# Re-pacing the projection, value, output-projection and post-attention chain steps inside the attention phase's issue order

A Trainium2 kernel in raw Bass, reviewed for correctness before it was run.

## The reference

~~~python
import numpy as np
import jax
import jax.numpy as jnp
def _softmax(x, axis=-1):
    return jax.nn.softmax(x, axis=axis)
def _gelu(x):
    return jax.nn.gelu(x, approximate=True)
def _silu(x):
    return jax.nn.silu(x)
def _sigmoid(x):
    return jax.nn.sigmoid(x)
def _layernorm(x, axis=-1, eps=1e-05):
    m = jnp.mean(x, axis=axis, keepdims=True)
    v = jnp.var(x, axis=axis, keepdims=True)
    return (x - m) / jnp.sqrt(v + eps)
def _scatter_add(tgt, idx, src, axis=0):
    return tgt.at[idx].add(src)
def _segment_sum(src, seg, n):
    return jax.ops.segment_sum(src, seg, n)
kernel_name = 'mk_cond_resid_d4_seqx_r4_2487bc'
def setup_inputs(seed: int=0):
    np.random.seed(seed)
    _w = jnp.asarray
    def _rec_inputs():
        import jax
        import jax.numpy as jnp
        _rk = jax.random.key(seed)
        x = -0.0002928 + 1 * jax.random.normal(jax.random.fold_in(_rk, 1), (8, 512, 256), jnp.float32)
        _lenS = 512 - jax.random.randint(jax.random.fold_in(_rk, 7), (8,), 0, max(1, 512 // 4) + 1, jnp.int32)
        _lenS2 = 512 - jax.random.randint(jax.random.fold_in(_rk, 8), (8,), 0, max(1, 512 // 4) + 1, jnp.int32)
        cond_256 = -0.106481 + 1.03144 * jax.random.normal(jax.random.fold_in(_rk, 12), (8, 64), jnp.float32)
        cond_64 = 0.0223021 + 1.01123 * jax.random.normal(jax.random.fold_in(_rk, 13), (8, 64), jnp.float32)
        _validS = jnp.arange(512)[None, :] < _lenS[:, None]
        _validS2 = jnp.arange(512)[None, :] < _lenS2[:, None]
        _causal = jnp.tril(jnp.ones((512, 512), dtype=bool))
        mask_SxS_bk1 = jnp.broadcast_to(_validS[0:1, :], (512, 512))
        return (x, cond_256, cond_64, mask_SxS_bk1)
    x, cond_256, cond_64, mask_SxS_bk1 = _rec_inputs()
    def _L0_cond_setup():
        import jax, jax.numpy as jnp
        import numpy as np
        EPS = 1e-06
        key = jax.random.key(seed)
        ks = jax.random.split(key, 8)
        B, S, E, C = (2, 512, 256, 64)
        x = jax.random.normal(ks[0], (B, S, E), dtype=jnp.float32)
        mask = jnp.triu(jnp.ones((S, S), dtype=bool), k=1)
        conditioning = jax.random.normal(ks[1], (B, C), dtype=jnp.float32)
        sc = 1.0 / np.sqrt(E)
        Wq = jax.random.normal(ks[2], (E, E), dtype=jnp.float32) * sc
        Wk = jax.random.normal(ks[3], (E, E), dtype=jnp.float32) * sc
        Wv = jax.random.normal(ks[4], (E, E), dtype=jnp.float32) * sc
        Wo = jax.random.normal(ks[5], (E, E), dtype=jnp.float32) * sc
        rms_scale = jnp.ones((E,), dtype=jnp.float32)
        Wc = jax.random.normal(ks[6], (2 * E, C), dtype=jnp.float32) * 0.02
        bc = jax.random.normal(ks[7], (2 * E,), dtype=jnp.float32) * 0.02
        return {'x': x, 'mask': mask, 'conditioning': conditioning, 'Wq': Wq, 'Wk': Wk, 'Wv': Wv, 'Wo': Wo, 'rms_scale': rms_scale, 'Wc': Wc, 'bc': bc}
    _L0_cond_all = _L0_cond_setup()
    _L0_cond_in = {k: v for k, v in _L0_cond_all.items() if k in ('Wq', 'Wk', 'Wv', 'Wo', 'rms_scale', 'Wc', 'bc')}
    del _L0_cond_all
    def _L1_cond_setup():
        import jax, jax.numpy as jnp
        import numpy as np
        TOP_K = 2
        EPS = 1e-06
        B, S, H, G, E, M = (2, 512, 256, 64, 8, 512)
        key = jax.random.key(seed)
        ks = jax.random.split(key, 16)
        s_h = 1.0 / np.sqrt(H)
        s_g = 1.0 / np.sqrt(G)
        s_m = 1.0 / np.sqrt(M)
        return {'x': jax.random.normal(ks[0], (B, S, H), jnp.float32), 'genre_embed': jax.random.normal(ks[1], (B, 1, G), jnp.float32), 'rms_w': jnp.ones((H,), jnp.float32), 'wg_W': jax.random.normal(ks[2], (H, E), jnp.float32) * s_h, 'wg_b': jnp.zeros((E,), jnp.float32), 'gg_W': jax.random.normal(ks[3], (G, E), jnp.float32) * s_g, 'gg_b': jnp.zeros((E,), jnp.float32), 'W1': jax.random.normal(ks[4], (E, H, M), jnp.float32) * s_h, 'b1': jnp.zeros((E, M), jnp.float32), 'W2': jax.random.normal(ks[5], (E, M, M), jnp.float32) * s_m, 'b2': jnp.zeros((E, M), jnp.float32), 'W3': jax.random.normal(ks[6], (E, M, H), jnp.float32) * s_m, 'b3': jnp.zeros((E, H), jnp.float32)}
    _L1_cond_all = _L1_cond_setup()
    _L1_cond_in = {k: v for k, v in _L1_cond_all.items() if k in ('rms_w', 'wg_W', 'wg_b', 'gg_W', 'gg_b', 'W1', 'b1', 'W2', 'b2', 'W3', 'b3')}
    del _L1_cond_all
    def _L2_cond_setup():
        import math
        import jax, jax.numpy as jnp
        import numpy as np
        from jax.scipy.linalg import cholesky, solve_triangular
        B, S, D, O, K, R = (4, 2048, 256, 256, 64, 64)
        def build_dct_basis(dim: int, num_bases: int) -> np.ndarray:
            num_bases = min(num_bases, dim)
            positions = np.arange(dim, dtype=np.float32)[None, :]
            modes = np.arange(num_bases, dtype=np.float32)[:, None]
            basis = np.cos(math.pi / float(dim) * (positions + 0.5) * modes)
            basis[0] = basis[0] / math.sqrt(2.0)
            basis = basis * math.sqrt(2.0 / float(dim))
            return basis.astype(np.float32)
        def _orthogonalize_mode_to_rank(raw: jnp.ndarray) -> jnp.ndarray:
            raw = raw.astype(jnp.float32)
            gram = raw.T @ raw
            eye = jnp.eye(raw.shape[1], dtype=jnp.float32)
            chol = cholesky(gram + 0.0001 * eye, lower=True)
            inv_chol = solve_triangular(chol, eye, lower=True)
            q = raw @ inv_chol.T
            signs = jnp.sign(jnp.sum(q * raw, axis=0, keepdims=True))
            signs = jnp.where(signs == 0, jnp.ones_like(signs), signs)
            return q * signs
        key = jax.random.key(seed)
        k1, k2, k3, k4, k5 = jax.random.split(key, 5)
        x = jax.random.normal(k1, (B, S, D), dtype=jnp.float32)
        spectral_coeff = jax.random.normal(k2, (B, K), dtype=jnp.float32)
        rank_coeff = jax.random.normal(k3, (B, R), dtype=jnp.float32)
        input_basis = jnp.asarray(build_dct_basis(D, K))
        diag = min(K, R)
        mode_to_rank = 0.02 * jax.random.normal(k4, (K, R), dtype=jnp.float32)
        mode_to_rank = mode_to_rank.at[:diag, :diag].add(jnp.eye(diag, dtype=jnp.float32))
        output_basis = 0.02 * jax.random.normal(k5, (R, O), dtype=jnp.float32)
        return {'x': x, 'spectral_coeff': spectral_coeff, 'rank_coeff': rank_coeff, 'input_basis': input_basis, 'mode_to_rank': mode_to_rank, 'output_basis': output_basis}
    _L2_cond_all = _L2_cond_setup()
    _L2_cond_in = {k: v for k, v in _L2_cond_all.items() if k in ('input_basis', 'mode_to_rank', 'output_basis')}
    del _L2_cond_all
    def _L3_cond_setup():
        import jax, jax.numpy as jnp
        import numpy as np
        EPS = 1e-08
        def hamilton(q1, q2):
            w1, x1, y1, z1 = (q1[..., i, :] for i in range(4))
            w2, x2, y2, z2 = (q2[..., i, :] for i in range(4))
            w = w1 * w2 - x1 * x2 - y1 * y2 - z1 * z2
            x = w1 * x2 + x1 * w2 + y1 * z2 - z1 * y2
            y = w1 * y2 - x1 * z2 + y1 * w2 + z1 * x2
            z = w1 * z2 + x1 * y2 - y1 * x2 + z1 * w2
            return jnp.stack([w, x, y, z], axis=-2)
        def _normalize(q):
            return q / jnp.sqrt(jnp.sum(q * q, axis=0, keepdims=True) + EPS)
        key = jax.random.key(seed)
        k1, k2, k3, k4 = jax.random.split(key, 4)
        B, T, d_model = (4, 1024, 256)
        quat_dim = d_model // 4
        x = jax.random.normal(k1, (B, T, d_model), dtype=jnp.float32)
        q_left = jax.random.normal(k2, (4, quat_dim), dtype=jnp.float32)
        q_right = jax.random.normal(k3, (4, quat_dim), dtype=jnp.float32)
        spectral_gate = jax.random.uniform(k4, (1, 1, 1, quat_dim), dtype=jnp.float32)
        return {'x': x, 'q_left': q_left, 'q_right': q_right, 'spectral_gate': spectral_gate}
    _L3_cond_all = _L3_cond_setup()
    _L3_cond_in = {k: v for k, v in _L3_cond_all.items() if k in ('q_right', 'spectral_gate')}
    del _L3_cond_all
    return {'x': x, 'cond_256': cond_256, 'cond_64': cond_64, 'mask_SxS_bk1': mask_SxS_bk1, 'L0_cond_Wq': _L0_cond_in['Wq'], 'L0_cond_Wk': _L0_cond_in['Wk'], 'L0_cond_Wv': _L0_cond_in['Wv'], 'L0_cond_Wo': _L0_cond_in['Wo'], 'L0_cond_rms_scale': _L0_cond_in['rms_scale'], 'L0_cond_Wc': _L0_cond_in['Wc'], 'L0_cond_bc': _L0_cond_in['bc'], 'L1_cond_rms_w': _L1_cond_in['rms_w'], 'L1_cond_wg_W': _L1_cond_in['wg_W'], 'L1_cond_wg_b': _L1_cond_in['wg_b'], 'L1_cond_gg_W': _L1_cond_in['gg_W'], 'L1_cond_gg_b': _L1_cond_in['gg_b'], 'L1_cond_W1': _L1_cond_in['W1'], 'L1_cond_b1': _L1_cond_in['b1'], 'L1_cond_W2': _L1_cond_in['W2'], 'L1_cond_b2': _L1_cond_in['b2'], 'L1_cond_W3': _L1_cond_in['W3'], 'L1_cond_b3': _L1_cond_in['b3'], 'L2_cond_input_basis': _L2_cond_in['input_basis'], 'L2_cond_mode_to_rank': _L2_cond_in['mode_to_rank'], 'L2_cond_output_basis': _L2_cond_in['output_basis'], 'L3_cond_q_right': _L3_cond_in['q_right'], 'L3_cond_spectral_gate': _L3_cond_in['spectral_gate']}
def reference(x, cond_256, cond_64, mask_SxS_bk1, L0_cond_Wq, L0_cond_Wk, L0_cond_Wv, L0_cond_Wo, L0_cond_rms_scale, L0_cond_Wc, L0_cond_bc, L1_cond_rms_w, L1_cond_wg_W, L1_cond_wg_b, L1_cond_gg_W, L1_cond_gg_b, L1_cond_W1, L1_cond_b1, L1_cond_W2, L1_cond_b2, L1_cond_W3, L1_cond_b3, L2_cond_input_basis, L2_cond_mode_to_rank, L2_cond_output_basis, L3_cond_q_right, L3_cond_spectral_gate):
    import jax
    import jax.numpy as jnp
    def _L0_cond_ref(x, mask, conditioning, Wq, Wk, Wv, Wo, rms_scale, Wc, bc):
        import jax, jax.numpy as jnp
        import numpy as np
        EPS = 1e-06
        B, S, E = x.shape
        H = 16
        D = E // H
        scale = D ** (-0.5)
        def proj(W):
            return (x @ W.T).reshape(B, S, H, D).transpose(0, 2, 1, 3)
        q, k, v = (proj(Wq), proj(Wk), proj(Wv))
        scores = jnp.einsum('bhsd,bhtd->bhst', q, k) * scale
        scores = jnp.where(mask[None, None, :, :], -jnp.inf, scores)
        attn = jax.nn.softmax(scores, axis=-1)
        out = jnp.einsum('bhst,bhtd->bhsd', attn, v)
        out = out.transpose(0, 2, 1, 3).reshape(B, S, E)
        out = out @ Wo.T
        rms = jnp.sqrt(jnp.mean(out * out, axis=-1, keepdims=True) + EPS)
        xn = out / rms * rms_scale
        mod = jax.nn.silu(conditioning) @ Wc.T + bc
        shift, sc = jnp.split(mod, 2, axis=-1)
        xn = xn * (1.0 + sc[:, None, :]) + shift[:, None, :]
        return xn
    def _L1_cond_ref(x, genre_embed, rms_w, wg_W, wg_b, gg_W, gg_b, W1, b1, W2, b2, W3, b3):
        import jax, jax.numpy as jnp
        import numpy as np
        TOP_K = 2
        EPS = 1e-06
        E = W1.shape[0]
        var = jnp.mean(x * x, axis=-1, keepdims=True)
        xn = rms_w * (x * jax.lax.rsqrt(var + EPS))
        gate = xn @ wg_W + wg_b + (genre_embed @ gg_W + gg_b)
        gate_w = jax.nn.softmax(gate, axis=-1)
        topk_w, topk_i = jax.lax.top_k(gate_w, TOP_K)
        cw = jnp.sum(jax.nn.one_hot(topk_i, E, dtype=x.dtype) * topk_w[..., None], axis=-2)
        h1 = jax.nn.relu(jnp.einsum('bsh,ehm->bsem', x, W1) + b1)
        h2 = jax.nn.relu(jnp.einsum('bsem,emn->bsen', h1, W2) + b2)
        out_e = jnp.einsum('bsen,enh->bseh', h2, W3) + b3
        return jnp.einsum('bseh,bse->bsh', out_e, cw)
    def _L2_cond_ref(x, spectral_coeff, rank_coeff, input_basis, mode_to_rank, output_basis):
        import math
        import jax, jax.numpy as jnp
        import numpy as np
        from jax.scipy.linalg import cholesky, solve_triangular
        B, S, D, O, K, R = (4, 2048, 256, 256, 64, 64)
        def build_dct_basis(dim: int, num_bases: int) -> np.ndarray:
            num_bases = min(num_bases, dim)
            positions = np.arange(dim, dtype=np.float32)[None, :]
            modes = np.arange(num_bases, dtype=np.float32)[:, None]
            basis = np.cos(math.pi / float(dim) * (positions + 0.5) * modes)
            basis[0] = basis[0] / math.sqrt(2.0)
            basis = basis * math.sqrt(2.0 / float(dim))
            return basis.astype(np.float32)
        def _orthogonalize_mode_to_rank(raw: jnp.ndarray) -> jnp.ndarray:
            raw = raw.astype(jnp.float32)
            gram = raw.T @ raw
            eye = jnp.eye(raw.shape[1], dtype=jnp.float32)
            chol = cholesky(gram + 0.0001 * eye, lower=True)
            inv_chol = solve_triangular(chol, eye, lower=True)
            q = raw @ inv_chol.T
            signs = jnp.sign(jnp.sum(q * raw, axis=0, keepdims=True))
            signs = jnp.where(signs == 0, jnp.ones_like(signs), signs)
            return q * signs
        mtr = _orthogonalize_mode_to_rank(mode_to_rank).astype(x.dtype)
        proj = jnp.einsum('bsd,kd->bsk', x, input_basis.astype(x.dtype))
        proj = proj * spectral_coeff[:, None, :]
        hidden = jnp.einsum('bsk,kr->bsr', proj, mtr)
        hidden = hidden * rank_coeff[:, None, :]
        out = jnp.einsum('bsr,ro->bso', hidden, output_basis.astype(x.dtype))
        return out
    def _L3_cond_ref(x, q_left, q_right, spectral_gate):
        import jax, jax.numpy as jnp
        import numpy as np
        EPS = 1e-08
        def hamilton(q1, q2):
            w1, x1, y1, z1 = (q1[..., i, :] for i in range(4))
            w2, x2, y2, z2 = (q2[..., i, :] for i in range(4))
            w = w1 * w2 - x1 * x2 - y1 * y2 - z1 * z2
            x = w1 * x2 + x1 * w2 + y1 * z2 - z1 * y2
            y = w1 * y2 - x1 * z2 + y1 * w2 + z1 * x2
            z = w1 * z2 + x1 * y2 - y1 * x2 + z1 * w2
            return jnp.stack([w, x, y, z], axis=-2)
        def _normalize(q):
            return q / jnp.sqrt(jnp.sum(q * q, axis=0, keepdims=True) + EPS)
        B, T, d_model = x.shape
        quat_dim = d_model // 4
        x_quat = x.reshape(B, T, 4, quat_dim)
        x_spectral = jnp.fft.fft(x_quat, axis=1)
        x_filtered = jnp.fft.ifft(x_spectral * spectral_gate, axis=1).real.astype(x.dtype)
        q_left_n = _normalize(q_left)
        q_right_n = _normalize(q_right)
        conj_sign = jnp.array([1.0, -1.0, -1.0, -1.0], dtype=x.dtype)[:, None]
        q_right_conj = q_right_n * conj_sign
        x_right = hamilton(x_filtered, q_right_conj)
        x_rotated = hamilton(q_left_n, x_right)
        return x_rotated.reshape(B, T, d_model)
    x = x + _L0_cond_ref(x, mask_SxS_bk1, cond_256, L0_cond_Wq, L0_cond_Wk, L0_cond_Wv, L0_cond_Wo, L0_cond_rms_scale, L0_cond_Wc, L0_cond_bc)
    x = x + _L1_cond_ref(x, cond_256[:, None, :], L1_cond_rms_w, L1_cond_wg_W, L1_cond_wg_b, L1_cond_gg_W, L1_cond_gg_b, L1_cond_W1, L1_cond_b1, L1_cond_W2, L1_cond_b2, L1_cond_W3, L1_cond_b3)
    x = x + _L2_cond_ref(x, cond_256, cond_64, L2_cond_input_basis, L2_cond_mode_to_rank, L2_cond_output_basis)
    x = x + _L3_cond_ref(x, cond_256, L3_cond_q_right, L3_cond_spectral_gate)
    return x
_drawn_inputs = setup_inputs
def setup_inputs(seed=0):
    import zlib
    import numpy as np
    out = dict(_drawn_inputs(seed))
    spreads = {'L0_cond_rms_scale': (1.0, 0.2),
     'L1_cond_rms_w': (1.0, 0.2),
     'L1_cond_wg_b': (0.0, 0.1),
     'L1_cond_gg_b': (0.0, 0.1),
     'L1_cond_b1': (0.0, 0.484),
     'L1_cond_b2': (0.0, 0.337),
     'L1_cond_b3': (0.0, 0.1)}
    factors = {}
    for name, (base, spread) in spreads.items():
        noise = np.random.default_rng([zlib.crc32(name.encode()), seed]).standard_normal(out[name].shape)
        drawn = base * np.exp(spread * noise) if base else spread * noise
        out[name] = jnp.asarray(drawn.astype(out[name].dtype))
    for name, factor in factors.items():
        out[name] = (out[name] * factor).astype(out[name].dtype)
    return out
~~~

## The kernel before

This version passed the check below.

Parts that the change does not touch are left out, as marked.

~~~python
import struct
import numpy as np
from contextlib import ExitStack
import concourse.bass as bass
import concourse.mybir as mybir
F32 = mybir.dt.float32
F32R = mybir.dt.float32r
BF16 = mybir.dt.bfloat16
U8 = mybir.dt.uint8
I32 = mybir.dt.int32
U32 = mybir.dt.uint32
ALU = mybir.AluOpType
ACT = mybir.ActivationFunctionType
AX = mybir.AxisListType
P = 128
B, S, E = 8, 512, 256
H = 16
D = E // H
C = 64
NX = 8
M = 512
KT = E // P
ST = S // P
NT = B * ST
GH = 4
NG = H // GH
GROUPS = B * NG
PARTS = 3
FIRST_SENDS = ((0, 2, 4), (1, 3), (5,)), ((1,), (), (4,))
FIRST_KEY_SENDS = ((0, 0),), ((5, 0), (2, 1), (3, 1))
FIRST_PROJECTS = range(2, 6)
PAIRS = [(0, 0), (1, 0), (0, 1), (1, 1), (0, 2), (2, 0)]
KQ = len(PAIRS) * D
ROW_PAIRS = 4
KR = ROW_PAIRS * D
ROW_HEADS = (0, 2, 1, 3)
RING = (0, 1, 2, 3, 4, 6, 7)
SEED_AHEAD = 3
STACK_STEPS = 3
MASKED = -7.0 * 2.0 ** 125
TWO_MINUS_ONES = struct.unpack("<f", struct.pack("<I", 0xBF80BF80))[0]
SHIFTS = 2
FLOOR = -1.0e38
TW = 256
TT = TW // P
TOPK = 2
NTILES = B * S * TOPK // TW + NX - 1
REGION = B * S + TW
NULL_ROW = NX * REGION
LOST_ROW = NULL_ROW + TW
RW = E + 2
KB = 64
BETA = 3
HT = M // P
CW = 512
NS, NL, NY, ROWS_FIRST = 7, 4, 3, 5
QD = E // 4
W_COLS = ((0, KT * M), (KT * M, (KT + HT) * M), ((KT + HT) * M, (KT + HT) * M + HT * E))
W_ALL = W_COLS[2][1]
B_ALL = 2 * HT + E
CHUNKS = NX * W_ALL // CW
CHUNK_BUFFERS = 3
WARM = 12
MATRIX_PAUSE = 0
KNOWN = B - 2
EARLY = (KNOWN * S * TOPK - NX * (TW - 1)) // TW
LATE = NTILES - EARLY
assert EARLY % 2 == 0
HALVES = EARLY // 2, (LATE + 1) // 2
TABLE_PARTS = 5
class Signal:
    def __init__(self, sem, events, step=1):
        self.sem, self.value, n = sem, {}, 0
        for event in events:
            n += step
            self.value[event] = n
    def at(self, event):
        return self.sem, self.value[event]
class Count:
    def __init__(self, sem, stages):
        self.sem, self.value, self.n, total = sem, {}, 0, 0
        for stage, steps in stages:
            total += steps
            self.value[stage] = total
    def at(self, stage, before=0):
        return self.sem, self.value[stage] - before
class Queue:
    def __init__(self, engine):
        self.engine, self.seen = engine, {}
    def wait_ge(self, sem, value):
        if value > self.seen.get(sem.name, 0):
            self.seen[sem.name] = value
            self.engine.wait_ge(sem, value)
def slot_of(h):
    g, hh = divmod(h, GH)
    return hh // 2 * (H // 2) + g * (GH // 2) + hh % 2
def pair_rows(half, r):
    if r < ROW_PAIRS:
        first, step = half * KR + r, ROW_PAIRS
    else:
        first, step = (KR, KR // 2)[half] + r - ROW_PAIRS, len(PAIRS) - ROW_PAIRS
    return slice(first, first + (D - 1) * step + 1, step)
def shift_rows_of(half):
    return slice(0, SHIFTS) if half else slice(KQ, KQ + SHIFTS)
def chain(b, out):
    apart = 2 if b == B - 1 else 1
    if b == 0:
        out.append(("shift_rows", b))
    for st in range(ST):
        yield
        out.append(("square_o", b, st))
    out.append(("residual", b))
    for _ in range({KNOWN - 1: 11, KNOWN: 16, B - 1: 6}.get(b, 8)):
        yield
    for st in range(ST):
        out.append(("scale", b, st))
        yield
    out.append(("normalised", b))
    for _ in range({KNOWN - 1: 3, B - 1: 10}.get(b, 5)):
        yield
    out.append(("keep", b))
    for k in range(KT):
        yield
        out.append(("turn_x1", b, k))
    for st in range(ST):
        out.append(("square_x1", b, st))
        yield
    out.append(("root_x1", b))
    for _ in range(4):
        yield
    out.append(("gate", b))
    yield
    out.append(("logits", b))
    for _ in range(7 if b == B - 1 else 2):
        yield
    for step in ("gate_max", "gate_exp", "gate_norm"):
        out.append((step, b))
        for _ in range(1 if step == "gate_exp" else apart):
            yield
    for k in range(TOPK):
        out.append(("pick", b, k))
        for _ in range(apart):
            yield
        out.append(("picked", b, k))
        if k == 0:
            for _ in range(apart):
                yield
    out.append(("count", b))
    if b + 1 < B:
        out.append(("shift_rows", b + 1))
    for _ in range(4 if b == KNOWN - 1 else 6):
        yield
    out.append(("place", b))
    yield
    out.append(("ranks", b))
    if b == B - 1:
        out.append(("pads",))
    tables = [("table", int(b == B - 1), part) for part in range(TABLE_PARTS)] if b in (KNOWN - 1, B - 1) else []
    out.append(("slot", b, 0))
    for _ in range(2):
        yield
        out.extend(tables[:1])
        del tables[:1]
    for k in range(TOPK):
        out.append(("index", b, k))
        if k + 1 < TOPK:
            out.append(("slot", b, k + 1))
        else:
            yield
            yield
        out.append(("weight", b, k))
        for st in range(ST):
            out.append(("scatter", b, k, st))
            if st % 2:
                yield
                out.extend(tables[:1])
                del tables[:1]
def matrices(out):
    out.append(("gram",))
    yield
    for j in range(KB - 1):
        out.append(("eliminate", j))
        yield
    for n in range(BETA + 3):
        out.append(("orthogonalise", n))
        yield
    for q in range(2):
        out.append(("norm", q))
        yield
        for n in range(BETA + 1):
            out.append(("root", q, n))
            yield
        out.append(("unit", q))
    out.append(("gate_quat",))
    for i in range(4):
        out.append(("right", i))
        yield
    for i in range(4):
        for k in range(4):
            out.append(("left", i, k))
            if k % 2:
                yield
    for j in range(4):
        out.append(("spread", j))
        yield
    out.append(("basis_copy",))
    for i in range(4):
        out.append(("basis_quat", i))
        yield
    out.append(("basis_done",))
    out.append(("ranked", 0))
    yield
    out.append(("mixed", 0))
    yield
    for b in range(2):
        out.append(("combined", b))
        yield
def attention_order(out):
    def project_steps(b):
        return [("project", b, qk, half) for qk in range(2) for half in range(2)]
    def value_steps(b):
        steps = [("project_v", b, st) for st in range(ST)]
        for n in reversed(range(STACK_STEPS if b else 0)):
            steps.insert(n + 1, ("stack", b, n))
        return steps
    def finish_steps(b):
        return [("project_o", b, st) for st in range(ST)] + [("chain", b)]
    chains, todo, rests, parted = [], [], [], []
    def work_off():
        step = todo.pop(0)
        if step[0] == "chain":
            chains.append(chain(step[1], out))
        else:
            out.append(step)
            if step[0] == "project":
                rests.append(("rest",) + step[1:])
        if todo and todo[0][0] == "stack":
            work_off()
    for half in range(2):
        for qk in range(2):
            step = ("project", 0, qk, half)
            if (qk, half) in ((1, 0), (0, 1)):
                out.append(("masks", half))
            out.extend((step, ("rest",) + step[1:]))
            if qk:
                out.append(("send_key", half, 0))
            out.append(("part",) + step[1:])
        out.append(("send_key", half, 1))
        for qk, part in ((0, 0), (0, 1), (1, 0), (0, 2), (1, 2)):
            out.append(("send", qk, half, part))
    out.append(("constants",))
    out.extend(value_steps(0))
    first_rows = [(i, hh, st) for n in range(2) for i in range(2) for st in range(ST) for hh in (2 * n, 2 * n + 1)]
    for i in range(GROUPS + 3):
        b = i // NG
        if i % NG == 0 and b + 1 < B:
            todo[:0] = project_steps(b + 1)
        if i % NG == 2 and b + 1 < B:
            todo += value_steps(b + 1)
        if i == 2:
            todo += [("prepare",), ("modulation",)]
        for k in range(ST):
            if i % NG == 2 and k == 2 and 0 <= b - 1 < B - 1:
                todo += finish_steps(b - 1)
            g, kt = (i - 2, k - 2) if k > 1 else (i - 3, ST - 2 + k)
            if 2 <= i < GROUPS:
                out.append(("rows", i, k))
            for n in range(GH):
                if i < 2:
                    found = first_rows[(i * ST + k) * GH + n]
                    out.extend((("one_row", *found), ("row", *found)))
                elif i < GROUPS:
                    out.append(("row", i, ROW_HEADS[n], k))
                if n == 0 and ((i, k) == (1, 2) or k == 0 and 2 <= i <= GROUPS):
                    out.append(("split_maxima", i - 1))
                if 0 <= i - 2 < GROUPS:
                    out.append(("col", i - 2, k, n))
                    if i == 2 and k % 2 == 0 and n == 2:
                        out.append(("clear", i - 2, k, 0))
                if (i, k, n) == (GROUPS + 2, 0, 2):
                    for m in range(HT):
                        out.append(("layer1", 0, m))
                if n == 2 and k % 2 == 0 and 0 <= g < GROUPS:
                    out.append(("weigh", g, kt))
                    out.append(("weigh", g, kt + 1))
                if i * ST + k in FIRST_PROJECTS and n == 1 and i < 2:
                    work_off()
                if n == (3 if i < 2 else 0) and rests:
                    step = rests.pop(0)
                    out.append(step)
                    parted.append(("part",) + step[1:])
                if n == 2 and parted:
                    out.append(parted.pop(0))
                if 0 <= i - 3 < GROUPS:
                    if (k, n) == (1, 1):
                        out.append(("normalise", i - 3))
                    elif (k, n) == (1, 3):
                        out.append(("divide", i - 3))
                    elif (k, n) == (2, 0) and i % 2 == 0:
                        out.append(("turn_back", i - 3))
                if (i < GROUPS or i < GROUPS + 2 and n % 2) and chains and next(chains[0], chains) is chains:
                    chains.pop(0)
                if (i, k, n) == (1, 2, 2) or (k, n) == (1, 3) and 2 <= i <= GROUPS:
                    out.append(("maxima_rows", i - 1))
            n, step = divmod((i - 1) * ST + k, 2)
            for name, c in ((("store_chunk", n - 2), ("split_chunk", n - 1), ("fetch_chunk", n)), ())[step]:
                if 0 <= c < CHUNKS:
                    out.append((name, c))
            if k == 3 and i == GROUPS - NG // 2:
                out.append(("first_weights",))
            if (i, k) == (GROUPS, 1):
                out.append(("near",))
                for j in range(2):
                    out.extend((("fetch_rows", j), ("fetch_biases", j)))
                out.append(("fetch_rows", 2))
                for layer in range(3):
                    out.append(("fetch_weights", layer, 0))
            if (i, k) == (GROUPS + 1, 2):
                out.append(("turn", 0))
            if (i, k) == (GROUPS + 1, 3):
                out.append(("stacks",))
                for layer in range(3):
                    out.append(("fetch_weights", layer, 1))
            for _ in range(2 if len(todo) > 12 else 1):
                if todo and i >= 2:
                    work_off()
    out.extend(todo)
    return chains
def expert_order(out, side, later):
    def fetch(layer, j):
        if j < NTILES:
            out.append(("fetch_weights", layer, j))
    def fetch_rows(j):
        if j < NTILES:
            out.extend((("fetch_rows", j), ("fetch_biases", j)))
    def add_output(j, tt):
        if j >= 0:
            out.append(("add", j, tt))
    def small_step(matrix):
        if next(later, out) is out and matrix:
            next(side, out)
    out.extend((("experts", "transfers"), ("fetch_biases", 2)))
    for j in range(3, ROWS_FIRST):
        fetch_rows(j)
    out.append(("quaternions",))
    fetch(0, 2)
    for j in range(NTILES):
        for m in range(HT):
            out.append(("layer2", j, m))
            small_step(m % 2 == 0)
            if (j, m) == (0, 1):
                out.extend((("experts", "engines"), ("turn", 1)))
        fetch(1, j + 2)
        add_output(j - 1, TT - 1)
        for m in range(HT):
            if j + 1 < NTILES:
                out.append(("layer1", j + 1, m))
            small_step(m == 1)
        fetch(0, j + 3)
        for tt in range(TT):
            out.append(("layer3", j, tt))
            small_step(tt == 0)
        fetch(2, j + 2)
        if j:
            fetch_rows(j - 1 + ROWS_FIRST)
        for tt in range(TT - 1):
            add_output(j, tt)
        if j + 2 < NTILES:
            out.append(("turn", j + 2))
    add_output(NTILES - 1, TT - 1)
    assert next(side, out) is out and next(later, out) is out
    for pair in range(1, B // 2 + 1):
        for step in ("ranked", "mixed"):
            if pair < B // 2:
                out.append((step, pair))
        if pair > 1:
            out.extend((("combined", 2 * pair - 2), ("combined", 2 * pair - 1)))
def final_order(out):
    for b in range(NL):
        out.append(("fetch_x2", b))
    for k in range(KT):
        out.append(("turn_x2", 0, k))
    for b in range(B):
        for k in range(KT if b + 1 < B else 0):
            out.append(("turn_x2", b + 1, k))
        for st in range(ST):
            out.append(("last", b, st))
        if b + NL < B:
            out.append(("fetch_x2", b + NL))
        out.append(("store", b))
def stages(order, name):
    return [tuple(at) for step, *at in order if step == name]
def build(nc, d, out):
    with ExitStack() as ctx:
        _build(nc, ctx, d, out)
def _build(nc, ctx, d, out):
    V, A, G, T = nc.vector, nc.scalar, nc.gpsimd, nc.tensor
    first, second, third = [], [], []
    side = []
    pieces = matrices(side)
    class Writer:
        def __init__(self):
            self.order = first
        def append(self, step):
            self.order.append(step)
        def extend(self, steps):
            self.order.extend(steps)
    writer = Writer()
    def piece_by_piece():
        for _ in range(MATRIX_PAUSE):
            yield
        for _ in pieces:
            writer.extend(side)
            side.clear()
            yield
        writer.extend(side)
        side.clear()
    def later(chains):
        for rest in chains:
            yield from rest
        for st in range(ST):
            writer.append(("project_o", B - 1, st))
            yield
        yield from chain(B - 1, writer)
    chains = attention_order(writer)
    writer.order = second
# ... lines 427 to 430 left out
    def sb(name, shape, dt=F32):
        return phase.enter_context(nc.sbuf_tensor(name, shape, dt))
    def lasting(name, shape, dt=F32):
        return ctx.enter_context(nc.sbuf_tensor(name, shape, dt))
    bank = [ctx.enter_context(nc.psum_tensor(f"bank{i}", [P, 512], F32)) for i in range(8)]
# ... lines 436 to 444 left out
    with nc.sbuf_tensor("stacks0", [P, 2, H, S], BF16) as stacks0:
        pass
    w0 = lasting("w0", [P, W_ALL // CW, 2, CW], F32R)
    with ExitStack() as before:
        x2T = [before.enter_context(nc.sbuf_tensor(f"x2T{i}", [P, KT, S], F32)) for i in range(2)]
        fin = [before.enter_context(nc.sbuf_tensor(f"fin{i}", [P, ST, E], F32)) for i in range(2)]
        x2b = [before.enter_context(nc.sbuf_tensor(f"x2b{i}", [P, ST, E], F32)) for i in range(NL)]
# ... lines 452 to 532 left out
    split_dram = nc.dram_tensor("split_parts", (B, 2, PARTS, H // 8 * P, S), BF16, kind="Internal").ap()
    modulation_dram = nc.dram_tensor("modulations", (B, 2 * E), F32, kind="Internal").ap()
    x2_dram = nc.dram_tensor("x2", (B * S + TW, E), F32, kind="Internal").ap()
    split_weights = nc.dram_tensor("split_weights", (NX, P, W_ALL // CW, 2, CW), U32, kind="Internal").ap()
    routed = nc.dram_tensor("routed", (LOST_ROW + P, RW), F32, kind="Internal").ap()
    def sem(name):
        return ctx.enter_context(nc.semaphore(name))
    def signal(name, events, step=1):
        return Signal(sem(name), events, step)
    def of(name):
        return stages(order, name)
    projects, rows_at, cols_at = of("project"), of("row"), of("col")
    b_st = [(b, st) for b in range(B) for st in range(ST)]
    projected = signal("projected", projects)
# ... lines 547 to 579 left out
    ab_high = signal("ab_high", [(b,) for b in range(B)])
    rests = signal("rests", of("rest"))
    gains = signal("gains", of("modulation"))
    max_found = signal("max_found", rows_at)
# ... lines 584 to 587 left out
    PICKS = {"gate_max": 1, "gate_norm": 2, "pick": 2, "picked": 2, "index": 1}
# ... lines 589 to 591 left out
    TABLE = 4, 7, 3, 4, 6
    tables = Count(sem("tables"), [(s, TABLE[s[2]] + ((0, 0, 0, 0, 5), (1, 1, 0, 0, 0))[s[1]][s[2]]) for s in order if s[0] == "table"])
    MATRIX = {"gram": 2, "eliminate": 3, "norm": 3, "unit": 1,
              "gate_quat": 1, "right": 4, "left": 2, "spread": 4, "basis_copy": 1, "basis_quat": 5, "basis_done": 1,
              "ranked": 1, "combined": 1}
    ROOT = (1,) + (4,) * BETA
    ORTHOGONAL = (2,) + ROOT[1:] + (3, 3)
    def matrix_steps(s):
        if s[0] in ("orthogonalise", "root"):
            return ORTHOGONAL[s[1]] if s[0] == "orthogonalise" else ROOT[s[2]]
        return MATRIX[s[0]] - (s[0] == "left" and s[2] == 0)
    matrix = Count(sem("matrix"), [(s, matrix_steps(s)) for s in order if s[0] in (*MATRIX, "orthogonalise", "root")])
    rows_split = signal("rows_split", of("turn"))
# ... lines 605 to 614 left out
    CHOICE = {"logits": 2, "gate_max": 1, "gate_norm": 1, "pick": 3, "picked": 2, "count": 1, "ranks": 7, "slot": 1, "index": 3,
              "weight": 1}
    gate_pool = Count(sem("gate_pool"), [(s, CHOICE[s[0]] - 2 * (s[0] in ("pick", "picked") and s[2] > 0) + 2 * (s == ("ranks", B - 1))) for s in order if s[0] in CHOICE and s[0::2] != ("weight", 0)])
    w_high = signal("w_high", of("split_chunk"))
    w_low = signal("w_low", of("split_chunk"))
    ROOTED = {"shift_rows": ST, "residual": 2 + 4 * BETA, "normalised": ST, "root_x1": 2 + 4 * BETA}
# ... lines 621 to 644 left out
    CONSTANTS = 29
    MASKS = 4
    CHANGED = 2 * NTILES
    N_ENDS = NX
    N_SMALL, N_COND, N_WO, N_QUAT = 9, 4, 2 * GH, 7
    PREPARED = 1 + KT + 3
    misc_stages = ("project", "project_v", "modulation", "maxima_rows", "project_o", "turn_x1", "gate", "place", "gram",
                   "eliminate", "turn", "mixed", "combined", "turn_x2")
    ring_end = order.index(("layer1", 0, 0))
    ring_users = []
    for s in order[:ring_end]:
# ... lines 656 to 658 left out
        elif s[0] == "one_row":
            ring_users.append(("row", *s[1:]))
        elif s[0] == "col" or s[0] in misc_stages:
            ring_users.append(s)
    ring_place = {s: n for n, s in enumerate(ring_users)}
    last_in = {RING[n % len(RING)]: s for n, s in enumerate(ring_users)}
    misc_users = [s for s in order[ring_end:] if s[0] in misc_stages]
    misc_place = {s: n for n, s in enumerate(misc_users)}
    col_place = {at: n for n, at in enumerate(cols_at)}
    row_place = {at: n for n, at in enumerate(rows_at)}
    def ring_before(step):
        n = ring_place[step] - len(RING)
        return ring_users[n] if n >= 0 else None
    seed_after = {}
    for gi in range(1, GROUPS):
        for kt in range(ST):
            choices = []
# ... lines 676 to 688 left out
    def evicted(step):
        name, *at = step
        at = tuple(at)
        if name in ("gram", "eliminate", "combined"):
            return matrix.at(step, 1 if name == "gram" else 0)
        return {"project": rests, "project_v": v_ready, "modulation": gains, "maxima_rows": max_rows, "project_o": o_ready,
                "turn_x1": x1T_ready, "gate": logits_ready, "place": ranks_ready, "mixed": mixed_ready, "turn": rows_split,
                "turn_x2": x2T_whole, "last": summed, "row": max_found, "col": exped}[name].at(at)
    def ring_bank(step):
        user = ring_before(step)
        return bank[RING[ring_place[step] % len(RING)]], user and evicted(user)
    def misc_bank(step):
        if step in ring_place:
# ... lines 702 to 711 left out
    LAST_GROUP = GROUPS - 1
# ... lines 713 to 723 left out
    def stacks_loaded(queue, b, half):
        if b == 0:
            queue.wait_ge(dma_first[half], 2 * 16 * len(PAIRS))
        else:
            for qk in range(2):
                queue.wait_ge(dma_stack[qk], 2 * 16 * len(PAIRS) * b)
    def first_rows(qk, half, part, r):
        assert PAIRS[r][qk] == part
        return ((qst, kst)[qk][0][pair_rows(half, r), half * (H // 2):(half + 1) * (H // 2), :], parts[qk][:, half, part, :])
    def last_col(b):
        return col_scored.at((b * NG + NG - 1, ST - 1, GH - 1))
# ... lines 735 to 776 left out
    def sync_program(engine):
# ... lines 778 to 799 left out
        for step in order:
            name, *at = step
            if name == "send":
                qk, half, part = at
                sp.wait_ge(*(high, middle, lows)[part].at((0, qk, half)))
                for r in FIRST_SENDS[qk][part]:
                    start(*first_rows(qk, half, part, r)).then_inc(dma_first[half], 16)
            elif name == "part" and at[0]:
                b, qk, half = at
                sp.wait_ge(*lows.at((b, qk, half)))
                start(split_dram[b, qk][:, half * P:(half + 1) * P, :].rearrange("n p s -> p n s"),
                      parts[qk][:, half]).then_inc(dma_parts[qk], 16)
            elif name == "stack":
                b, n = at
                for qk in range(2):
                    sp.wait_ge(dma_parts[qk], 32 * b)
                    if b >= 2:
                        sp.wait_ge(*last_col(b - 2))
                    for r in range(n, len(PAIRS), STACK_STEPS):
                        for half in range(2):
                            start((qst, kst)[qk][b % 2][pair_rows(half, r), half * (H // 2):(half + 1) * (H // 2), :],
                                  split_dram[b, qk, PAIRS[r][qk]][half * P:(half + 1) * P, :].rearrange("(d h) s -> d h s", d=D)
                                  ).then_inc(dma_stack[qk], 16)
            elif name == "project_v":
                b, st = at
                if st == ST - 1 and b + 2 < B:
                    load_x(b + 2)
            elif name == "constants":
# ... lines 828 to 884 left out
            elif name == "project_o":
                b, st = at
                if b == 0 and st < 2:
                    load_gain(st)
            elif name == "shift_rows":
# ... lines 890 to 918 left out
            elif name == "fetch_rows":
# ... lines 920 to 922 left out
                for k in range(TOPK):
                    sp.wait_ge(dma_scatter[k], 16 * ST * (B if j >= EARLY else KNOWN))
                if j >= EARLY:
                    sp.wait_ge(dma_ends, 16 * N_ENDS)
# ... lines 927 to 958 left out
    def tensor_program(engine):
# ... lines 960 to 965 left out
        def products(ps, weights, factors):
            for k, (w, x) in enumerate(zip(weights, factors)):
                for n, (p, q) in enumerate(((0, 0), (0, 1), (1, 0))):
                    product = T.matmul(ps, w[p], x[q], start=(k == 0 and n == 0), stop=(k == len(weights) - 1 and n == 2))
            return product
        def row_product(gi, hh, st):
# ... lines 972 to 1009 left out
        for step in order:
            name, *at = step
            if name == "project":
                b, qk, half = at
                ps = take(misc_bank(step))
# ... lines 1015 to 1041 left out
            elif name == "col":
                gi, kt, hh = at
                b, at_slot = gi // NG, slot_of(gi % NG * GH + hh)
                stack = slice(0, P) if hh // 2 else slice(0, KQ + SHIFTS)
                ps, freed = ring_bank(step)
                seed = (gi, kt, hh) in seeded.value
# ... lines 1048 to 1052 left out
                pe.wait_ge(constants_made, CONSTANTS)
                limit = seed or (gi, kt, hh) in cleared.value
                product = T.matmul(ps[:, :], kst[b % 2][stack, at_slot, kt * P:(kt + 1) * P], qst[b % 2][stack, at_slot, :],
                                   start=not seed, stop=limit, skip_group_check=seed)
                if not limit:
# ... lines 1058 to 1060 left out
            elif name == "weigh":
                gi, kt = at
                b = gi // NG
                if kt == 0 and gi:
                    pe.wait_ge(*normal.at((gi - 1,), 2 + (gi - 1) % 2))
                pe.wait_ge(masks_made, MASKS)
# ... lines 1067 to 1071 left out
                for hh in range(GH):
                    h = gi % NG * GH + hh
                    product = T.matmul(bank[5][32 * hh:32 * hh + D + 1, :], vaug[b % 2][:, kt, h, :],
                                       pt[col_place[gi, kt, hh] % len(pt)][:, :], start=(kt == 0), stop=(kt == ST - 1))
                product.then_inc(weighed.sem, 1)
            elif name == "maxima_rows":
# ... lines 1078 to 1177 left out
    def scalar_program(engine):
# ... lines 1179 to 1183 left out
        for step in order:
            name, *at = step
            if name == "project":
                b, qk, half = at
                ps, _ = misc_bank(step)
                act.wait_ge(*projected.at((b, qk, half)))
                if b == 1:
                    for sent in dma_first:
                        act.wait_ge(sent, 2 * 16 * len(PAIRS))
                elif b:
                    act.wait_ge(dma_parts[qk], 32 * (b - 1))
                A.activation(parts[qk][:, half, 0, :], ps[:, :], ACT.Copy).then_inc(high.sem, 1)
            elif name == "send_key":
                half, n = at
                for r, part in FIRST_KEY_SENDS[n]:
                    act.wait_ge(*(high, middle)[part].at((0, 1, half)))
                    nc.scalar.dma_start(*first_rows(1, half, part, r)).then_inc(dma_first[half], 16)
            elif name == "part":
                b, qk, half = at
                n = project_place[b, qk, half]
                act.wait_ge(*rests.at((b, qk, half)))
                A.activation(parts[qk][:, half, 1, :], rest[n % 2][:, :], ACT.Copy).then_inc(middle.sem, 1)
            elif name == "project_v":
# ... lines 1207 to 1227 left out
            elif name == "col":
                gi, kt, hh = at
                n = col_place[gi, kt, hh]
                act.wait_ge(*col_scored.at((gi, kt, hh)))
                if n >= len(pt):
                    act.wait_ge(*weighed.at(cols_at[n - len(pt)][:2]))
                ps, _ = ring_bank(step)
                A.activation(pt[n % len(pt)][:, :], ps[:, :], ACT.Exp, scale=float(D) ** -0.5).then_inc(exped.sem, 1)
                after = seed_after.get((gi, kt, hh))
                if after:
# ... lines 1238 to 1298 left out
            elif name in ("layer1", "layer2"):
# ... lines 1300 to 1309 left out
                place = rectified.value[n, j, m] - 1
                if place >= len(full):
                    act.wait_ge(hidden_low.sem, place - len(full) + 1)
                A.activation(full[place % len(full)][:, :], ps[:, 0:TW], ACT.Relu,
                             bias=biases[j % NS][:, column:column + 1]).then_inc(rectified.sem, 1)
            elif name == "layer3":
# ... lines 1316 to 1341 left out
    def vector_program(engine):
# ... lines 1343 to 1349 left out
        def side_stage(step):
# ... lines 1351 to 1407 left out
            elif name == "right":
                i, = at
                R = (((0, 1), (1, 1), (2, 1), (3, 1)), ((1, -1), (0, 1), (3, -1), (2, 1)),
# ... lines 1411 to 1414 left out
            elif name == "left":
                i, k = at
                L = (((0, 1), (1, -1), (2, -1), (3, -1)), ((1, 1), (0, 1), (3, -1), (2, 1)),
# ... lines 1418 to 1454 left out
        for step in order:
            name, *at = step
            if name == "rest":
                b, qk, half = at
                n = project_place[b, qk, half]
                ps, _ = misc_bank(("project", *at))
                dve.wait_ge(*projected.at((b, qk, half)))
                dve.wait_ge(*high.at((b, qk, half)))
                if n >= 2:
                    dve.wait_ge(*lows.at(projects[n - 2]))
                V.tensor_tensor(rest[n % 2][:, :], ps[:, :], parts[qk][:, half, 0, :], ALU.subtract).then_inc(rests.sem, 1)
            elif step == ("masks", 0):
                dve.wait_ge(dma_masks[0], 16)
# ... lines 1468 to 1513 left out
            elif name == "clear":
                gi, kt, hh = at
                pr = pt[col_place[gi, kt, hh] % len(pt)]
                dve.wait_ge(*exped.at((gi, kt, hh)))
                dve.wait_ge(masks_made, MASKS)
# ... lines 1519 to 1577 left out
            elif name == "table":
                late, part = at
                start, n = (EARLY, LATE) if late else (0, EARLY)
                end, base, taken, shifted = (tb[:, i] for i in range(4, 8))
                number = tile_no[:, start:start + n]
                expert, left8, first_tile, chunk, used = (tv[:, i, 0:n] for i in range(5))
                slots = slice(2 + start, 2 + start + n)
                if part == 0:
                    b = (KNOWN, B)[late] - 1
                    dve.wait_ge(*gate_pool.at(("ranks", b)))
                    counts = run[b % 2][:, ST, :]
# ... lines 1589 to 1596 left out
                    v(V.tensor_copy, tb[:, 1], tb[:, 0])
                elif part == 1:
                    for i, width in enumerate((1, 2, 4)):
                        v(V.tensor_copy, tb[:, 2 + i, 0:width], tb[:, 1 + i, 0:width])
                        v(V.tensor_tensor, tb[:, 2 + i, width:], tb[:, 1 + i, width:], tb[:, 1 + i, :NX - width], ALU.add)
                    v(V.tensor_tensor, base, end, tb[:, 0], ALU.subtract)
                    if late:
                        v(V.tensor_tensor, shifted, base, taken, ALU.subtract)
                elif part == 2:
                    v(V.tensor_tensor, tj[:, 0, 0:n], over_tiles(end, n), over_experts(number, n), ALU.is_le)
                    v(V.tensor_reduce, expert, tj[:, 0, 0:n], AX.X, ALU.add)
                    v(V.tensor_scalar, left8, expert, -1.0, float(NX), ALU.mult, ALU.add)
                elif part == 3:
                    v(V.tensor_tensor, tj[:, 1, 0:n], over_tiles(rev, n), over_experts(left8, n), ALU.is_equal)
                    v(V.tensor_tensor, tj[:, 0, 0:n], tj[:, 1, 0:n], over_tiles(shifted if late else base, n), ALU.mult)
                    v(V.tensor_reduce, first_tile, tj[:, 0, 0:n], AX.X, ALU.add)
                    v(V.tensor_tensor, chunk, number, first_tile, ALU.subtract)
                elif part == 4:
                    if not late:
                        v(V.memset, loaded[:, 0:1], 0.0)
# ... lines 1617 to 1639 left out
            elif name in ("layer1", "layer2"):
                n = int(name[-1])
                j, m = at
                hi, lo = (part[:, m, :] for part in (hid1, hid2)[n - 1][j % 2])
                h = full[(rectified.value[n, j, m] - 1) % len(full)]
                if j >= 2:
                    dve.wait_ge(*last_product(n, j - 2))
# ... lines 1647 to 1671 left out
            elif step in matrix.value:
                side_stage(step)
        assert matrix.n == matrix.value["combined", B - 1] and gate_n[0] == gate_dve.value["index", B - 1, TOPK - 1]
    def gpsimd_program(engine):
        pool = Queue(engine)
# ... lines 1677 to 1699 left out
        for step in order:
            name, *at = step
            if name == "part":
                b, qk, half = at
                n = project_place[b, qk, half]
# ... lines 1705 to 1800 left out
            elif name == "ranks":
                b, = at
                now, before = run[b % 2], run[(b + 1) % 2]
                pool.wait_ge(*ranks_ready.at((b,)))
                if b == KNOWN + 1:
                    pool.wait_ge(*tables.at(("table", 0, 0)))
                choice(G.tensor_copy, now[:, 0], before[:, ST])
# ... lines 1808 to 1841 left out
            elif name == "add":
                j, tt = at
                pool.wait_ge(*y_scaled.at((j, tt)))
                pool.wait_ge(dma_x1, 16 * (B if j >= EARLY else KNOWN))
                if j:
                    pool.wait_ge(dma_add, 16 * TT * j)
# ... lines 1848 to 1855 left out
def kernel(**inputs):
# ... lines 1857 to 1870 left out
    arrays = {
        "x": x, "xT": x.T, "mask": mask, "maskT": mask.T,
        "cond": a["cond_256"], "condT": a["cond_256"].T, "cond_pairs": np.stack([pairs(a["cond_256"]), pairs(a["cond_64"])], axis=1),
        "WqT": by_halves(a["L0_cond_Wq"].T), "WkT": by_halves(a["L0_cond_Wk"].T), "WvT": a["L0_cond_Wv"].T, "WoT": a["L0_cond_Wo"].T,
        "rms_scale": a["L0_cond_rms_scale"], "WcT": a["L0_cond_Wc"].T, "bc": a["L0_cond_bc"],
# ... lines 1876 to 1885 left out
    d = {n[3:]: nc.dram_tensor(n, v.shape, mybir.dt.from_np(v.dtype), kind="ExternalInput").ap()
         for n, v in arrays.items()}
    out = nc.dram_tensor("out", (B * S, E), F32, kind="ExternalOutput").ap()
# ... lines 1889 to 1892 left out
~~~

## The change

The change spreads the side work of the attention loop more evenly. Queued projections, value products and output projections are now taken mainly on odd `k`, in the middle and at the end of the step. A projection's `rest` subtraction moves ahead of the next row products, and each post-attention chain starts right after its last `project_o`. To fill the slots gained, chains of the first batches space their `scale` and `square_x1` steps two slots apart, so one chain fills one batch's 64 slots.

~~~diff
--- before.py
+++ after.py
@@ -113,9 +113,10 @@
     for _ in range({KNOWN - 1: 11, KNOWN: 16, B - 1: 6}.get(b, 8)):
         yield
     for st in range(ST):
         out.append(("scale", b, st))
-        yield
+        for _ in range(2 if b < KNOWN - 1 else 1):
+            yield
     out.append(("normalised", b))
     for _ in range({KNOWN - 1: 3, B - 1: 10}.get(b, 5)):
         yield
     out.append(("keep", b))
@@ -123,9 +124,10 @@
         yield
         out.append(("turn_x1", b, k))
     for st in range(ST):
         out.append(("square_x1", b, st))
-        yield
+        for _ in range(2 if b < KNOWN - 1 else 1):
+            yield
     out.append(("root_x1", b))
     for _ in range(4):
         yield
     out.append(("gate", b))
@@ -233,9 +235,9 @@
         else:
             out.append(step)
             if step[0] == "project":
                 rests.append(("rest",) + step[1:])
-        if todo and todo[0][0] == "stack":
+        if todo and todo[0][0] in ("stack", "chain"):
             work_off()
     for half in range(2):
         for qk in range(2):
             step = ("project", 0, qk, half)
@@ -261,8 +263,12 @@
             todo += [("prepare",), ("modulation",)]
         for k in range(ST):
             if i % NG == 2 and k == 2 and 0 <= b - 1 < B - 1:
                 todo += finish_steps(b - 1)
+            if i >= 2 and rests:
+                step = rests.pop(0)
+                out.append(step)
+                parted.append(("part",) + step[1:])
             g, kt = (i - 2, k - 2) if k > 1 else (i - 3, ST - 2 + k)
             if 2 <= i < GROUPS:
                 out.append(("rows", i, k))
             for n in range(GH):
@@ -284,9 +290,11 @@
                     out.append(("weigh", g, kt))
                     out.append(("weigh", g, kt + 1))
                 if i * ST + k in FIRST_PROJECTS and n == 1 and i < 2:
                     work_off()
-                if n == (3 if i < 2 else 0) and rests:
+                if k % 2 and n == 1 and i >= 2 and todo and todo[0][0] != "project":
+                    work_off()
+                if i < 2 and n == 3 and rests:
                     step = rests.pop(0)
                     out.append(step)
                     parted.append(("part",) + step[1:])
                 if n == 2 and parted:
@@ -320,11 +328,10 @@
             if (i, k) == (GROUPS + 1, 3):
                 out.append(("stacks",))
                 for layer in range(3):
                     out.append(("fetch_weights", layer, 1))
-            for _ in range(2 if len(todo) > 12 else 1):
-                if todo and i >= 2:
-                    work_off()
+            if todo and i >= 2 and (k % 2 or i >= GROUPS - 2):
+                work_off()
     out.extend(todo)
     return chains
 def expert_order(out, side, later):
     def fetch(layer, j):
~~~

## The check

The check is the build for the chip, then a run in the instruction-level simulator with its race detector on. The run must end, and the outputs must be finite and agree with the reference within bounds. The ways it can end:

A. it passes
B. a data race: two accesses to the same memory (SBUF, PSUM or DRAM) that nothing orders, a PSUM bank conflict among them
C. a semaphore race: a wait that different increments can meet, or an increment or clear that is not ordered with a wait and can change what the wait sees
D. deadlock or hang: instructions wait on each other for ever, whether the build finds the cycle, the simulator stops, or the run times out
E. NaN or inf turns up in an output or on the way
F. wrong values: finite, but they differ from the reference by more than the check allows
G. a read of memory that was never written or still holds another tile's data, or an access out of bounds
H. the build refuses the kernel: no space, an operand or instruction that the hardware rules do not allow, or a check of the builder such as low-precision accumulation
I. the chip stops the program with an error

## The review, before the run

Only the generators that build `order` change. Every engine walks this one list, and most counts come from it through `Signal`, `Count` and `ring_users`. The main questions are therefore whether all steps are still emitted, and whether any wait now points at a later step.

**Queue draining.**
- Batch 1's four projects still go out through `FIRST_PROJECTS`.
- At i=2..3, the four value steps with their stacks, then `prepare` and `modulation`, are gone by (3,1).
- In a steady batch, projects leave at the ends of (4m,1), (4m,3), (4m+1,1), (4m+1,3).
- Four value work-offs and four `project_o` then use exactly the eight places at odd k of 4m+2 and 4m+3. The recursion appends the chain with the last one.
- `todo` is empty before the next `todo[:0] = project_steps(b + 1)`.
- For batch 6, `i >= GROUPS - 2` gives po0 at (30,2), po1 and po2 in (30,3), po3 plus chain at (31,0). Nothing is left for `out.extend(todo)`.

**Chain length.** For b<5 there are 63 yields, so 64 calls: (4b+8,0,0) to (4b+11,3,3). The next chain is appended right after that.
- Chain 5 takes 55 calls from (28,0,0) and ends at (31,1,2), before `fetch_rows` 0 at (32,1) waits on the `KNOWN` scatters.
- Chain 6 gets 25 calls in this phase instead of 13, so `scale` and `normalised` move ahead of the expert markers. `keep`, `turn_x1` and `gate` stay behind them.
- `later` is shorter, so its exhaustion assert holds.

**Project, rest, part, stack.** `rest` now directly follows `project`, so the bank's release comes earlier than before.
- The last part of a batch is at (4m+2,0), n=2. The first stack is at (4m+2,1), n=1.
- The sync queue therefore issues all part DMAs before `sp.wait_ge(dma_parts[qk], 32 * b)`.
- `last_col(b - 2)` is emitted at (4(b-1)+1,3), before the stack. Stacks finish before row group 4b.
- `rest[n % 2]` is still guarded by `lows.at(projects[n - 2])`, and `parts` by `32 * (b - 1)`.

**Values and output projection.** The last `weigh` on the old `vaug` is at (4(b-1)+2,0). The first value step is now at k=1, which is later than before. `project_o` still follows `turn_back` at (2,0). It meets the previous chain near call 52, well past `scale`, so reuse of those buffers is less tight.

**PSUM ring.** This deserves the least trust. Seven banks are shared, and more side users now cluster in k=1.
- At (10,1) the order is C0 C1 pv C2 C3 gate maxima pv. The visible lines suggest, without showing it, that four rows are taken together next.
- On that reading, the following four columns inherit banks from gate, maxima, pv and the first row.
- A seeded column uses `start=not seed`, so by the PSUM page of the Trainium skill it adds only where the bits were left set. A partial-width predecessor would be wrong.
- The `choices` filter is not shown. The old order already put pv, po, gate, place and turn_x1 in front of columns, so the filter must cope with each kind.
- Unseeded columns fall back to the extra product under `if not limit`, so losing a seed should cost only time. A selection that cannot be empty would fail the build.
- Row predecessors stay safe. With the place step at (30,3,1) the third and fourth columns inherit the second and third rows, which are released earlier in order.
- The last ring users are unchanged, and the total count is equal, so the hand-over to the expert banks is the same.

**DMA semaphores.** `scatter` of batch 6 moves 12 small steps earlier, from tile 4 into tile 3, still after `add` of tile 0. The `KNOWN` waits keep their order.

**Numerics.** The arithmetic is the same. Only which columns are seeded can differ.

A 76, B 4, C 3, D 8, E 1, F 3, G 1, H 3, I 1.

Forecast: A

## The result

The version deadlocked.

~~~text
DeadlockException: Deadlock detected!
simulate(): machine quiescent with 48 timeline(s) still parked — deadlock:
  core 0 I-10111: parked on SemWait { wait: SyncWait { sync_type: semaphore, id: 160, ant_name: Some("gate_pool"), wait_mode: sem_ge_imm, wait_value: Some(2), wait_reg: None }, receive_overhead_ns: 7 }
  core 0 I-10113: parked on DeviceAcquire { device: Engine { engine: DVE, component: WAIT_STAGE }, role: OTHER, parts: DeviceParts { mask: 65535, mode: 0 } }
  core 0 I-13927: parked on SemWait { wait: SyncWait { sync_type: semaphore, id: 126, ant_name: Some("logits_ready"), wait_mode: sem_ge_imm, wait_value: Some(1), wait_reg: None }, receive_overhead_ns: 8 }
  core 0 I-16901: parked on DeviceAcquire { device: Engine { engine: PE, component: WAIT_STAGE }, role: OTHER, parts: DeviceParts { mask: 65535, mode: 0 } }
  core 0 I-16901: parked on SemWait { wait: SyncWait { sync_type: semaphore, id: 126, ant_name: Some("logits_ready"), wait_mode: sem_ge_imm, wait_value: Some(1), wait_reg: None }, receive_overhead_ns: 29 }
  core 0 I-16902: parked on DeviceAcquire { device: Engine { engine: PE, component: WAIT_STAGE }, role: OTHER, parts: DeviceParts { mask: 65535, mode: 0 } }
  core 0 I-16904: parked on DeviceAcquire { device: Engine { engine: PE, component: WAIT_STAGE }, role: OTHER, parts: DeviceParts { mask: 65535, mode: 0 } }
  core 0 I-16905: parked on DeviceAcquire { device: Engine { engine: PE, component: WAIT_STAGE }, role: OTHER, parts: DeviceParts { mask: 65535, mode: 0 } }
  core 0 I-16907: parked on DeviceAcquire { device: Engine { engine: PE, component: WAIT_STAGE }, role: OTHER, parts: DeviceParts { mask: 65535, mode: 0 } }
  core 0 I-16908: parked on DeviceAcquire { device: Engine { engine: PE, component: WAIT_STAGE }, role: OTHER, parts: DeviceParts { mask: 65535, mode: 0 } }
  core 0 I-16910: parked on DeviceAcquire { device: Engine { engine: PE, component: WAIT_STAGE }, role: OTHER, parts: DeviceParts { mask: 65535, mode: 0 } }
  core 0 I-16911: parked on DeviceAcquire { device: Engine { engine: PE, component: WAIT_STAGE }, role: OTHER, parts: DeviceParts { mask: 65535, mode: 0 } }
  core 0 I-16915: parked on DeviceAcquire { device: Engine { engine: PE, component: ISSUE_QUEUE }, role: OTHER, parts: DeviceParts { mask: 65535, mode: 0 } }
  core 0 I-334: parked on SemWait { wait: SyncWait { sync_type: semaphore,
~~~

## The repair

A later version passed the same check. Against the failing version:

~~~diff
--- before.py
+++ after.py
@@ -122,19 +122,19 @@
     out.append(("keep", b))
     for k in range(KT):
         yield
         out.append(("turn_x1", b, k))
     for st in range(ST):
         out.append(("square_x1", b, st))
         for _ in range(2 if b < KNOWN - 1 else 1):
             yield
     out.append(("root_x1", b))
-    for _ in range(4):
+    for _ in range(3 if b < KNOWN - 1 else 4):
         yield
     out.append(("gate", b))
     yield
     out.append(("logits", b))
     for _ in range(7 if b == B - 1 else 2):
         yield
     for step in ("gate_max", "gate_exp", "gate_norm"):
         out.append((step, b))
         for _ in range(1 if step == "gate_exp" else apart):
~~~

## Why

**The fault is a cycle through the PSUM ring.** A bank's next user was moved ahead, in issue order, of the step that frees the bank.

**Where the gate lands.** Chain 0 is appended by the last `project_o` at the end of (i, k) = (7, 3). Its first call comes at (8, 0, n = 0), and one call follows per `n`.
- The `square_o` loop and the eight pauses use yields 1 to 12.
- The four `scale` steps, now two yields each, use 13 to 20. The five after `normalised` use 21 to 25, and the two of `turn_x1` use 26 and 27.
- The four `square_x1` steps, also two each, use 28 to 35. The `for _ in range(4)` after `root_x1` uses 36 to 39.
- `("gate", 0)` is therefore emitted in call 40, at (10, 1, 3). `("logits", 0)` is emitted in call 41, at (10, 2, 0).

**The ring.** `RING` has seven banks, so a user inherits from the user seven places before it. After the gate come:
1. `maxima_rows`, at (1, 3) of the same group.
2. The `project_v` worked off at the end of k = 1.
3. Users three to six: the four rows of `("rows", 10, 2)`. The lines that register them are left out; four together is inferred.
4. User seven: `("col", 8, 2, 0)`.

So this column takes the gate's bank, and `evicted` makes PE wait for `logits_ready` at 1. The tool shows exactly that wait at I-16901.

**Code order.** Inside slot (10, 2, 0) the column is emitted first. The chain call that emits `logits` runs at the end of the slot.
- The Scalar queue meets the column first and waits at `act.wait_ge(*col_scored.at((gi, kt, hh)))` for a product that PE has not issued.
- The copy that frees the bank stands behind that wait, on the reading that the Scalar engine makes it at `logits`.
- PE waits for `logits_ready`, and the Scalar engine waits for PE.

**The other parked engines.** The Vector engine waits for `gate_pool` at 2 (I-10111, whose engine is read from the DVE row I-10113 beside it), which is the count of the first `logits` step. This fits `gate_max`, emitted in call 43 at (10, 2, 2), so Vector has already passed `logits` and is not the holder. The Pool engine cannot read PSUM, and I-13927, waiting for `logits_ready`, fits its `logits` step. That leaves the Scalar engine.

**Why the earlier version passed.** There the chain started at (9, 1, 0), with gate in call 32 at (11, 0, 3) and `logits` at (11, 1, 0). One `project_o`, four rows and one column lay between: six users, one short of the ring. The change moved the gate into the group's k = 1, where `maxima_rows` supplies the seventh.

**The repair.** `for _ in range(3 if b < KNOWN - 1 else 4):` is its only line. Gate moves to (10, 1, 2) and `logits` to (10, 1, 3). Only one column is taken between them.
- The seventh user after the gate is now the fourth row of `("rows", 10, 2)`, emitted after `logits`.
- This removes the cycle. It does not silence the check.
- Batches 1 to 4 have the same yields and places, so the line mends them too.

The doubled yields and the new chain start set the bad phase. The repair leaves them in place, with the moved `rest` steps and the odd-k work-offs.

**Not settled.** The printed message breaks off before any row that shows the Scalar engine, and the line that increments `logits_ready` is left out. Holding that engine responsible rests on elimination and on the repair.

## On a chip

A chip would hang too: the engines' in-order queues would wait on semaphores that can never be met. This rests on the waits in the code, on the reading above of the Scalar engine, and on the Trainium skill's page Debugging Trainium Hangs, which lists unsatisfiable semaphore waits as a cause of kernel hangs; no chip run is shown.

## The review in hindsight

The review had the decisive fact and asked the wrong question of it. It wrote the order at (10,1) as "C0 C1 pv C2 C3 gate maxima pv" and concluded "the following four columns inherit banks from gate, maxima, pv and the first row." It then treated this only as a matter of seeding and `has_written` bits. It shows no check of whether the gate's bank is freed before the first of those columns is taken.

For rows at another place it did ask, and found the predecessors "released earlier in order". The same question about gate and column was open to reading. `evicted` maps `gate` to `logits_ready`. `chain` puts a `yield` between `("gate", b)` and `("logits", b)`. In `attention_order` the chain call comes after the slot's `col`. Call 41 therefore puts `logits` behind column (8, 2, 0).

The increment itself is left out, so the order could only raise a strong suspicion. The review gave D 8 and never traced this cycle.

## What to carry to other kernels

When a change re-paces a shared issue order, recount for every ring user who takes its bank N places later, and whether the step that frees the bank stands before that taker in the order. With N or more users between the step that fills a bank and the step that empties it, the taker stands before the freeing step, and the kernel hangs if the engine that frees the bank must first get past a wait on the taker. Here six passed and seven deadlocked. Count rows taken together as separate users, and repeat the count wherever a pause crosses a point where several users are taken together.
